# A change to a kernel

A Trainium2 kernel in raw Bass. Each change is traced through the code before it is run; then its result is given, and at the end why.

## The inputs

From the reference program:

~~~python
kernel_name = 'mk_gnn_preln_d2_gnn_r32_10fe89'
~~~

The reference program's inputs, by name, type and shape:

~~~text
x: float32 [50000, 128]
src: int32 [50000]
dst: int32 [50000]
edge_attr_64: float32 [50000, 64]
L0_gnn_Wq: float32 [128, 128]
L0_gnn_bq: float32 [128]
L0_gnn_Wk: float32 [128, 128]
L0_gnn_bk: float32 [128]
L0_gnn_Wv: float32 [128, 128]
L0_gnn_bv: float32 [128]
L0_gnn_Wskip: float32 [128, 128]
L0_gnn_bskip: float32 [128]
L1_gnn_W_kernel: float32 [128, 256]
L1_gnn_W_bias: float32 [256]
L1_gnn_We_kernel: float32 [64, 128]
L1_gnn_We_bias: float32 [128]
~~~

## The kernel

This version passes the check below. Parts that the changes do not touch are left out, as marked.

~~~python
from contextlib import ExitStack
import numpy as np
import concourse.bass as bass
from concourse import mybir
from concourse.alu_op_type import AluOpType as ALU
F32 = mybir.dt.float32
BF16 = mybir.dt.bfloat16
I32 = mybir.dt.int32
ACT = mybir.ActivationFunctionType
AX_X = mybir.AxisListType.X
N, D, E, HEADS, DE = 50000, 128, 50000, 4, 64
CH = D // HEADS
NODES = 100
TILES = N // NODES
WIN = 128
B = 10
BATCHES = TILES // B
BH = B * HEADS
EPS = 1e-5
BIG = 3.0e38
SCALE = 1.0 / float(np.sqrt(CH))
ROWS = 125
EROWS = E // ROWS
# ... lines 24 to 29 stand in the diff
RSQRT_BITS = float(0x5F3759DF)
NEWTON = 3
STAT_STEPS = 4 + 3 * NEWTON + 1
NEVER = 2.0 * TILES
PARTS = (slice(0, 112), slice(112, ROWS))
FOURS = ((0, 4), (4, 8), (8, 10))
HALVES = ((0, 5), (5, 10))
N_ITEM = 8
ITEM = {"h0": 1, "h1": 2, "q0": 3, "q1": 4, "m0": 5, "q2": 6, "m1": 7, "m2": 8}
# ... lines 39 to 45 left out
def wait(eng, sem, value):
    if value > 0:
        eng.wait_ge(sem, value)
# ... lines 49 to 54 left out
def real(k):
    return 0 <= k < BATCHES
def build(nc, x, edges, ea, Wq, bq, Wk, bk, Wv, bv, Ws, bs, W1, b1, We, be, out):
    x1 = nc.dram_tensor("x1_rows", (N, XW), F32, kind="Internal").ap()
    kv_rows = nc.dram_tensor("kv_rows", (N, 2 * D), F32, kind="Internal").ap()
    stat_rows = nc.dram_tensor("stat_rows", (N, 2), F32, kind="Internal").ap()
    seg_rows = nc.dram_tensor("seg_rows", (TILES, SEG), F32, kind="Internal").ap()
    starts_dram = nc.dram_tensor("window_starts", (2 * TG, ROWS), I32, kind="Internal").ap()
    with ExitStack() as ctx:
# ... lines 64 to 67 left out
        def sem(name):
            return ctx.enter_context(nc.semaphore(name))
# ... lines 70 to 83 left out
        kv_raw = sb("kv", [128, 4 * B * 2 * D])
        xn_raw = sb("xn", [128, 5 * B * D])
        xo_raw = sb("xo", [128, 4 * B * XW])
        hT_raw = sb("hT", [128, 3 * B * NODES])
        q_raw = sb("q", [128, 2 * B * D])
        mT_raw = sb("memberT", [128, 2 * B * WIN])
        mem_raw = sb("member", [128, 3 * B * NODES])
        vw_raw = sb("vw", [128, B * D])
        prod_raw = sb("prod", [128, B * D])
        hn_raw = sb("hn", [128, B * D])
        kvs = kv_raw[:].rearrange("e (s t c) -> e s t c", s=4, t=B)
        xn = xn_raw[0:NODES, :].rearrange("n (s t c) -> n s t c", s=5, t=B)
        xo = xo_raw[0:NODES, :].rearrange("n (s t c) -> n s t c", s=4, t=B)
        hnT = hT_raw[:].rearrange("c (s t n) -> c s t n", s=3, t=B)
# ... lines 98 to 101 left out
        prod = prod_raw[:].rearrange("e (t c) -> e t c", t=B)
# ... lines 103 to 105 left out
        fmax = sb("fmax", [BH, WIN])
        smax = sb("smax", [BH, WIN])
        dl = sb("dl", [BH, WIN])
        er = sb("er", [BH, WIN])
        fsum = sb("fsum", [BH, WIN])
        tot = sb("tot", [BH, WIN])
        tot_e = sb("tot_e", [BH, WIN])
        rtot = sb("rtot", [BH, WIN])
        wr = sb("wr", [BH, WIN])
        st = sb("st", [128, 2, 2 * B, 6])
        ssum = sb("ssum", [128, 2 * B])
        sdif = sb("sdif", [128, 2 * B])
        svar = sb("svar", [128, 2 * B])
        sd2 = sb("sd2", [128, 2 * B])
        sv2 = sb("sv2", [128, 2 * B])
        var = sb("var", [128, 2 * B])
        guess = sb("guess", [128, 2, 2 * B], I32)
        nwt = sb("nwt", [128, 2, 2 * B])
        nstat = sb("nstat", [NODES, 2, TILES])
        pstat = sb("pstat", [ROWS, PB * B, 2])
# ... lines 126 to 132 stand in the diff
        xs1 = kv_raw[:, 0:4 * B * XW].rearrange("e (s t c) -> e s t c", s=4, t=B)
        eaw = kv_raw[:, 4 * B * XW:4 * B * (XW + EW)].rearrange("e (s t c) -> e s t c", s=4, t=B)
        xn1 = xn_raw[0:NODES, 0:4 * B * XW].rearrange("n (s t c) -> n s t c", s=4, t=B)
        y1 = xo_raw[0:NODES, 0:4 * B * D].rearrange("n (s t c) -> n s t c", s=4, t=B)
        hn1 = hn
        hs1 = vw
        haT = hT_raw[:, 0:4 * 4 * NODES].rearrange("c (s t h n) -> c s t h n", s=4, t=2, h=2)
        aeT = mT_raw[0:EW + 1, 0:4 * 5 * NODES].rearrange("c (s t n) -> c s t n", s=4, t=5)
        heads_i = xo_raw[0:1, 0:400].bitcast(I32)
        heads_f = xo_raw[0:1, 400:800]
        cmp1 = xo_raw[0:ROWS, 800:2400].rearrange("r (g e) -> r g e", g=TG)
        row_e = xo_raw[0:ROWS, 2400:3400].bitcast(I32).rearrange("r (g e) -> r g e", g=TG)
        cmp2 = xo_raw[0:ROWS, 3400:3900].rearrange("r (g e) -> r g e", g=TG)
        all_e = xo_raw[0:ROWS, 3900:4700].bitcast(I32)
        falls = xo_raw[0:ROWS, 4700:5100]
        thr = sb("thr", [ROWS, TG])
        cnt1 = sb("cnt1", [ROWS, TG])
        row_f = sb("row_f", [ROWS, TG])
        row_i = sb("row_i", [ROWS, TG], I32)
        cnt2 = sb("cnt2", [ROWS, TG])
        lo_f = sb("lo_f", [ROWS, TG])
        st_f = sb("st_f", [ROWS, 2 * TG])
        st_p = sb("st_p", [ROWS, TG], I32)
        st_i = sb("st_i", [2 * TG, ROWS], I32)
# ... lines 157 to 163 left out
        long_count_f = sb("long_count_f", [1, 1])
        long_count = sb("long_count", [1, 1], I32)
        next_long = sb("next_long", [1, TILES], I32)
        first_chunk = sb("first_chunk", [1, TILES], I32)
        end_chunk = sb("end_chunk", [1, TILES], I32)
        win_i = prod_raw[0:ROWS, 0:1024].bitcast(I32).rearrange("r (g e) -> r g e", g=TG)
        src_f = vw_raw[0:ROWS, 0:512].rearrange("r (g e) -> r g e", g=TG)
        drel_f = vw_raw[0:ROWS, 512:1024].rearrange("r (g e) -> r g e", g=TG)
        cnt_f = hn_raw[0:ROWS, 0:512].rearrange("r (g e) -> r g e", g=TG)
# ... lines 173 to 179 stand in the diff
            return q_raw[0:rows, first:first + width]
        taken = [0]
        lt_xn = spare(NODES, XW)
        lt_xs = spare(ROWS, XW)
        lt_hn = spare(NODES, D)
        lt_hs = spare(ROWS, D)
        lt_hnT = spare(128, NODES)
        lt_hsT = spare(128, ROWS)
        lt_member = spare(ROWS, NODES)
# ... lines 189 to 217 left out
        const_load = sem("const_load")
        const_made = sem("const_made")
        bias_step = sem("bias_step")
        bias_placed = sem("bias_placed")
        search = sem("search")
        heads_load = sem("heads_load")
        heads_spread = sem("heads_spread")
        rows_gather = sem("rows_gather")
        starts_turned = sem("starts_turned")
        starts_out = sem("starts_out")
        starts_in = sem("starts_in")
        zeroed = sem("zeroed")
        all_edges_load = sem("all_edges_load")
        list_step = sem("list_step")
        falls_summed = sem("falls_summed")
        windows_in = sem("windows_in")
        idx_step = sem("idx_step")
        idx_turned = sem("idx_turned")
        idx_all = sem("idx_all")
        seg_out = sem("seg_out")
        stat_out = sem("stat_out")
        stat_in = sem("stat_in")
        stat_turned = sem("stat_turned")
        stat_ready = sem("stat_ready")
        ones_set = sem("ones_set")
        long_done = [sem("L0_long_done"), sem("L1_long_done")]
        class Table:
# ... lines 245 to 251 stand in the diff
                self.hT = s("h_turned")
                self.hT_sb = s("h_turned_copied")
                self.kv = s("kv_ready")
                self.kv_sb = s("kv_copied")
                self.stored = [s("kv_stored0"), s("kv_stored1")]
        class Attend:
            def __init__(self):
                def s(name):
                    return sem("L0_" + name)
# ... lines 261 to 263 left out
                self.relu = s("relu_done")
# ... lines 265 to 280 left out
        class Message:
            def __init__(self):
                def s(name):
                    return sem("L1_" + name)
                self.xs = [[s(f"gathered{n}_{h}") for h in range(2)] for n in range(4)]
# ... lines 286 to 288 left out
                self.relu = s("relu_done")
# ... lines 290 to 296 left out
        class LongTiles:
            def __init__(self, n):
                def s(name):
                    return sem(f"L{n}_long_{name}")
                self.n = n
                self.rows = s("rows_loaded")
                self.edges = s("edges_loaded")
# ... lines 304 to 316 left out
        P, A, R = Table(), Attend(), Message()
        S0, S1 = LongTiles(0), LongTiles(1)
        block = ctx.enter_context(nc.Block())
        dst_rows = edges.rearrange("(r c) two -> r (c two)", c=ROWS)
# ... lines 321 to 327 left out
        def long_tiles(eng, S, before, chunk, after):
            stored_all(eng, S.n)
            eng.wait_ge(list_step, 13)
            count = eng.value_load(long_count[0:1, 0:1], min_val=0, max_val=TILES)
            cursor = eng.alloc_register(f"L{S.n}_cursor_{eng.engine.name}")
            chunks = eng.alloc_register(f"L{S.n}_chunks_{eng.engine.name}")
            eng.reg_mov(cursor, 0)
            eng.reg_mov(chunks, 1)
            for primed, by in S.first[eng.engine.name]:
                eng.sem_inc(primed, by)
            with eng.If(count > 0):
                with eng.Fori(1, count + 1) as i:
                    tile = eng.value_load(next_long[0:1, bass.ds(eng.snap(cursor), 1)], min_val=0, max_val=TILES - 1)
                    first = eng.value_load(first_chunk[0:1, bass.ds(tile, 1)], min_val=0, max_val=EROWS - 1)
                    end = eng.value_load(end_chunk[0:1, bass.ds(tile, 1)], min_val=1, max_val=EROWS)
                    if before:
                        before(i, tile, eng.snap(chunks))
                    with eng.Fori(first, end) as c:
                        if chunk:
                            chunk(c, tile, eng.snap(chunks))
                        eng.reg_add(chunks, chunks, 1)
                    if after:
                        after(i, tile, eng.snap(chunks))
                    eng.reg_mov(cursor, tile + 1)
# ... lines 352 to 361 stand in the diff
                for r in PARTS:
                    sp.dma_start(rows[r, :, :], kvp[r, b % 2, :, :]).then_inc(P.stored[b % 2], 16)
            def stats_out(g):
                sp.wait_ge(P.stat, STAT_STEPS * 5 * (g + 1))
                nodes = stat_rows[ROWS * NODES * g:ROWS * NODES * (g + 1), :]
                with nc.allow_non_contiguous_dma(reason="80 bytes a run, once"):
                    sp.dma_start(nodes.rearrange("(b p t) s -> p b (t s)", b=B, t=B),
                                 pstat[:, 100 * g:100 * (g + 1), :].rearrange("p (b t) s -> p b (t s)", b=B)
# ... lines 370 to 375 stand in the diff
                table_load(b)
            for j, w in enumerate((Wq, Wk, Wv, Ws)):
                sp.dma_start(w0[:, j, :], w).then_inc(const_load, 16)
            for j, b in enumerate((bk, bv)):
                sp.dma_start(kvb[:, j * D:(j + 1) * D], b.partition_broadcast(128)).then_inc(const_load, 16)
            with nc.allow_non_contiguous_dma(reason="400 words, once"):
                sp.dma_start(heads_i, edges.rearrange("(r c) two -> r c two", c=ROWS)[:, 0, 1:2]
                             .rearrange("r o -> o r")).then_inc(heads_load, 16)
# ... lines 384 to 389 stand in the diff
            for j, b in enumerate((bq, bk, bv, bs)):
                sp.dma_start(brow[:, j, :], b.rearrange("(o n) -> o n", o=1)).then_inc(const_load, 16)
            sp.dma_start(brow[:, 4:6, :].rearrange("o j n -> o (j n)"),
                         b1.rearrange("(o n) -> o n", o=1)).then_inc(const_load, 16)
            sp.dma_start(berow[:], be.rearrange("(o n) -> o n", o=1)).then_inc(const_load, 16)
            sp.dma_start(all_e, edges.rearrange("(r c) two -> r (c two)", c=EROWS)).then_inc(all_edges_load, 16)
            sp.wait_ge(list_step, 1)
            with nc.allow_non_contiguous_dma(reason="a word a partition, once"):
                sp.dma_start(next_e[0:ROWS - 1, :], edges.rearrange("(r c) two -> r c two", c=EROWS)[1:ROWS, 0, 1:2]
# ... lines 399 to 402 left out
            def starts_trip():
                sp.wait_ge(search, 9)
                sp.dma_start(starts_dram, st_i[:]).then_inc(starts_out, 16)
                sp.wait_ge(starts_out, 16)
                sp.dma_start(starts[0:1, 0:2 * TILES], starts_dram.rearrange("(o g) r -> o (g r)", o=1)
                             ).then_inc(starts_in, 16)
            def segments_out():
                sp.wait_ge(idx_step, 5)
# ... lines 411 to 425 stand in the diff
                    stats_out(3)
            stats_in(3)
            def nodes(k, j):
                if j == 0:
                    wait(sp, A.xo, 3 * (k - 4))
                    if k == 0:
                        sp.wait_ge(list_step, 13)
                first = B * NODES * k + 2 * NODES * j
                rows = x[first:first + 2 * NODES, :].rearrange("(t n) c -> n t c", n=NODES)
                sp.dma_start(xn[:, k % 5, 2 * j:2 * j + 2, :], rows).then_inc(A.xn[k % 5], 16)
            def after(k, j):
                if j == 1:
                    wait(sp, A.prod, min(3 * k + 2, 3 * BATCHES))
# ... lines 439 to 444 left out
            def segments(k):
                wait(sp, A.soft, N_SOFT * (k - 1))
                if k == 0:
                    sp.wait_ge(seg_out, 16)
                rows = seg_rows[B * k:B * (k + 1), :].unsqueeze(1).to_broadcast([B, HEADS, SEG])
                sp.dma_start(segk[:, k % 2, :], rows).then_inc(A.seg[k % 2], 16)
            def store(m):
                sp.wait_ge(A.stat, STAT_STEPS * (m + 1))
# ... lines 453 to 464 stand in the diff
                        nodes(k + 4, j)
                    if j == 1 and k >= 3 and k % 2 == 1:
                        store((k - 3) // 2)
                    if j == 3 and k >= 1 and real(k + 1):
                        segments(k + 1)
            def long_rows(S, table, width):
                def before(i, tile, n):
                    sp.wait_ge(S.dve_tile, i * T_DVE[S.n])
                    sp.sem_inc(S.go, 1)
                    sp.dma_start(lt_xn[:, 0:width], table[bass.ds(tile * NODES, NODES), :]).then_inc(S.rows, 16)
                return before
            def long_edges(S):
                def chunk(c, tile, n):
                    sp.wait_ge(S.dve, n * C_DVE[S.n])
                    sp.sem_inc(S.go, 1)
                    sp.dma_start(chunk_e[:], edges[bass.ds(c * ROWS, ROWS), :]).then_inc(S.edges, 16)
                    if S is S1:
                        sp.dma_start(lt_ea[:, 0:DE], ea[bass.ds(c * ROWS, ROWS), :]).then_inc(S.feat, 16)
                return chunk
            def long_store(S, to, width):
                def after(i, tile, n):
                    sp.wait_ge(S.dve_tile, i * T_DVE[S.n] + T_DVE[S.n])
                    sp.sem_inc(S.go, 1)
                    sp.dma_start(to[bass.ds(tile * NODES, NODES), :], lt_xo[:, 0:width]).then_inc(S.stored, 16)
# ... lines 489 to 501 stand in the diff
                    sp.dma_start(eaw[:, k % 4, t, 0:DE], ea[bass.ds(start, WIN), :]).then_inc(R.ea[k % 4], 16)
            def nodes1(k, j):
                if j == 0:
                    wait(sp, R.y, 3 * (k - 3))
                first = B * NODES * k + 2 * NODES * j
                rows = x1[first:first + 2 * NODES, :].rearrange("(t n) c -> n t c", n=NODES)
                sp.dma_start(xn1[:, k % 4, 2 * j:2 * j + 2, :], rows).then_inc(R.xn[k % 4], 16)
            def store1(k):
# ... lines 510 to 526 stand in the diff
        @block.gpsimd
        def _(pool):
            pool.memset(ones[:], 1.0).then_inc(const_made, 1)
            pool.memset(ident[:], 0.0).then_inc(const_made, 1)
            pool.iota(iota[:], pattern=[[1, NODES]], base=0, channel_multiplier=0,
                      allow_small_or_imprecise_dtypes=True).then_inc(const_made, 1)
            pool.iota(thr[:], pattern=[[ROWS * NODES, TG]], base=0, channel_multiplier=NODES,
                      allow_small_or_imprecise_dtypes=True).then_inc(const_made, 1)
            pool.iota(tile_no, pattern=[[1, TILES]], base=0, channel_multiplier=0,
# ... lines 536 to 541 left out
            def search_rows():
                pool.wait_ge(search, 4)
                for g in range(TG):
# ... lines 545 to 547 left out
            def window_pairs():
                pool.wait_ge(search, 8)
                for g in range(TG):
                    pool.indirect_dma_start(out=win_i[:, g, :], out_offset=None, in_=edges,
# ... lines 552 to 562 left out
            pool.wait_ge(idx_all, 3)
            for p in range(2):
                pool.wait_ge(P.stored[p], 32 * (PB // 2))
            for k in range(BATCHES):
                gathers(k)
            def long_gather(S, table, width):
                def chunk(c, tile, n):
                    pool.wait_ge(S.edges, n * 16)
# ... lines 571 to 578 left out
            def gathers1(k):
                wait(pool, R.relu, 2 * B * (k - 3))
# ... lines 581 to 585 left out
            for k in range(BATCHES):
# ... lines 587 to 589 left out
        def _(dve):
            dve.memset(next_e[:], E).then_inc(list_step, 1)
# ... lines 592 to 596 left out
            dve.memset(st[:], 0.0).then_inc(zeroed, 1)
# ... lines 598 to 601 left out
            def stat_math(n, src, rstd, shift, c, r=128):
# ... lines 603 to 615 left out
                    return dve.scalar_tensor_tensor(shift, ssum[0:r, c], -0.5, rstd, ALU.mult, ALU.mult)
                m = (n - 4) // 3
                y = guess[0:r, m % 2, c].bitcast(F32)
                if (n - 4) % 3 == 0:
                    return dve.tensor_tensor(nwt[0:r, 0, c], y, y, ALU.mult)
                if (n - 4) % 3 == 1:
                    return dve.scalar_tensor_tensor(nwt[0:r, 1, c], nwt[0:r, 0, c], -0.5, var[0:r, c],
                                                    ALU.mult, ALU.mult)
                better = guess[0:r, (m + 1) % 2, c].bitcast(F32) if m < NEWTON - 1 else rstd
# ... lines 625 to 634 stand in the diff
                if n == 0:
                    dve.wait_ge(P.bn, 2 * (m + 1))
                wait(dve, P.stat, STAT_STEPS * m + n)
                cols = slice(2 * B * m, 2 * B * (m + 1))
                stat_math(n, st[0:ROWS, m % 2, :, :], pstat[:, cols, 0], pstat[:, cols, 1], slice(0, 2 * B), ROWS
                          ).then_inc(P.stat, 1)
            def table_rows(b, j):
                n = 5 * b + j
                dve.wait_ge(P.kv, n + 1)
                if n < 5:
                    dve.wait_ge(const_load, 16 * 15)
                if j == 0:
                    wait(dve, P.stored[b % 2], 32 * (b // 2))
                dve.tensor_tensor(kvp[:, b % 2, 2 * j:2 * j + 2, :],
                                  banks[2 + n % 4][0:ROWS, :].rearrange("p (t c) -> p t c", t=2),
                                  kvb[0:ROWS, :].unsqueeze(1).to_broadcast([ROWS, 2, 2 * D]), ALU.add
                                  ).then_inc(P.kv_sb, 1)
# ... lines 652 to 654 left out
            def search_first():
                dve.wait_ge(heads_spread, 1)
                for g in range(TG):
# ... lines 658 to 664 left out
            def search_second():
                dve.wait_ge(rows_gather, 16 * TG)
                for g in range(TG):
# ... lines 668 to 674 left out
                dve.tensor_scalar(st_f[:, 0:TG], lo_f[:], float(E - WIN), None, ALU.min)
                dve.tensor_scalar(st_p[:], lo_f[:], float(E - WIN), None, ALU.min)
                dve.tensor_copy(st_f[:, TG:2 * TG], lo_f[:]).then_inc(search, 1)
            def search_end():
                dve.wait_ge(starts_turned, 1)
                dve.tensor_copy(st_i[:], banks[6][0:2 * TG, 0:ROWS]).then_inc(search, 1)
# ... lines 681 to 695 left out
            def order_falls():
# ... lines 697 to 703 left out
                dve.memset(starts[0:1, 2 * TILES:2 * TILES + 1], E)
            def list_long_tiles():
# ... lines 706 to 716 left out
                dve.tensor_scalar(is_long, run_len, float(WIN), unsorted[:, 0:1], ALU.is_gt, ALU.max
# ... lines 718 to 732 left out
            def window_rows():
                dve.wait_ge(windows_in, 16 * TG)
                dve.tensor_copy(src_f, win_i[:, :, 0::2])
                for g in range(TG):
# ... lines 737 to 740 left out
                dve.tensor_tensor(fresh[:, :, 1:WIN], drel_f[:, :, 1:WIN], drel_f[:, :, 0:WIN - 1], ALU.not_equal
# ... lines 742 to 747 left out
                for g in range(TG):
                    ins = dve.tensor_tensor_scan(deg_f[:, g, :], seg_t[:, g, 1, 0:WIN], cnt_f[:, g, :], 0.0,
# ... lines 750 to 752 left out
                for g in range(TG):
                    ins = dve.tensor_tensor_scan(cnt_f[:, g, ::-1], seg_t[:, g, 0, 1:WIN + 1][:, ::-1],
                                                 deg_f[:, g, ::-1], -BIG, ALU.add, ALU.max)
                ins.then_inc(idx_step, 1)
            def window_cols(n):
                dve.wait_ge(idx_turned, n + 1)
                to = (src_all, drel_all, wdeg_all)[n]
                src = banks[6 + n % 2][:, 0:TILES]
                if n < 2:
                    ins = dve.tensor_copy(to[:], src)
                else:
                    ins = dve.tensor_scalar(to[:], src, 1.0, None, ALU.max)
                ins.then_inc(idx_all, 1)
            def stats_cols(g):
                dve.wait_ge(stat_turned, g + 1)
                dve.tensor_copy(nstat[:, :, ROWS * g:ROWS * (g + 1)],
# ... lines 769 to 808 stand in the diff
                if m == 1:
                    order_falls()
                if m == 2:
                    dve.wait_ge(const_made, 7)
                    search_first()
                if m == 4:
                    search_second()
                if m == 5:
# ... lines 817 to 832 left out
                if m == PAIRS:
                    stats_cols(3)
            def members(k, part):
                first, last = ((0, 4), (4, B))[part]
                dve.wait_ge(idx_all, 3)
# ... lines 838 to 860 left out
            def soft_step(k, n):
# ... lines 862 to 869 left out
                add_row, keep_row = segk[:, k % 2, 0:WIN + 1], segk[:, k % 2, WIN + 1:SEG]
                if n == 0:
                    ins = dve.tensor_tensor_scan(fmax[:], add_row[:, 0:WIN], banks[5][0:BH, 0:WIN], -BIG,
                                                 ALU.add, ALU.max)
                elif n == 1:
                    ins = dve.tensor_tensor_scan(smax[:, ::-1], add_row[:, 1:WIN + 1][:, ::-1], fmax[:, ::-1], -BIG,
                                                 ALU.add, ALU.max)
                elif n == 2:
                    wait(dve, A.exp, k)
                    ins = dve.tensor_tensor(dl[:], banks[5][0:BH, 0:WIN], smax[:], ALU.subtract)
                elif n == 3:
                    ins = dve.tensor_tensor_scan(fsum[:], keep_row[:, 0:WIN], er[:], 0.0, ALU.mult, ALU.add)
                elif n == 4:
                    ins = dve.tensor_tensor_scan(tot[:, ::-1], add_row[:, 1:WIN + 1][:, ::-1], fsum[:, ::-1], -BIG,
# ... lines 884 to 910 left out
            def x1_stats(k, g):
# ... lines 912 to 914 left out
                if g == 0:
                    wait(dve, A.stat, STAT_STEPS * (m - 2) + 1)
                    if m < 2:
                        dve.wait_ge(P.stat, STAT_STEPS * PAIRS)
                for t in range(first, last):
                    ins = dve.bn_stats(st[0:NODES, m % 2, B * (k % 2) + t, :], xo[:, 2 * (m % 2) + k % 2, t, 0:D])
                if g == 2:
                    ins.then_inc(A.bn, 1)
            def x1_stat_step(m, n):
# ... lines 924 to 927 left out
                stat_math(n, st[0:NODES, m % 2, :, :], both[:, :, :, D].rearrange("n s t -> n (s t)"),
                          both[:, :, :, D + 1].rearrange("n s t -> n (s t)"), slice(0, 2 * B), NODES
                          ).then_inc(A.stat, 1)
            def step0(k):
                this, prev, nxt = real(k), real(k - 1), real(k + 1)
                m = (k - 3) // 2
                turn = k % 2 == 1 and 0 <= m < BATCHES // 2
                def stats(*numbers):
                    for n in numbers:
                        if turn:
                            x1_stat_step(m, n)
                if this:
                    scores(k, 0)
                stats(0)
                if this:
                    scores(k, 1)
                stats(1)
                if prev:
                    soft_step(k - 1, 0)
                stats(2)
                if prev:
                    soft_step(k - 1, 1)
                stats(3)
                if prev:
                    soft_step(k - 1, 2)
                stats(4)
                if nxt:
                    members(k + 1, 0)
                stats(5)
                if prev:
                    soft_step(k - 1, 3)
                stats(6)
                if prev:
                    soft_step(k - 1, 4)
                stats(7)
                if prev:
                    soft_step(k - 1, 5)
                stats(8)
                if prev:
                    soft_step(k - 1, 6)
                stats(9)
                if prev:
                    soft_step(k - 1, 7)
                stats(10)
                if this:
                    scores(k, 2)
                stats(11)
                if prev:
                    weigh(k - 1)
                stats(12)
                if this:
                    head_sums(k)
                stats(13)
                if nxt:
# ... lines 982 to 989 left out
            for k in range(-1, BATCHES + 2):
                step0(k)
            def members1(k, first, last):
                if first == 0:
                    wait(dve, R.ae, 2 * (k - 2))
                    wait(dve, R.ha, 5 * (k - 2))
                    if k < 3:
                        dve.wait_ge(A.agg, 3 * BATCHES)
# ... lines 998 to 1027 left out
            def step1(k):
                this, prev, nxt = real(k), real(k - 1), real(k + 1)
# ... lines 1030 to 1032 left out
                if nxt:
# ... lines 1034 to 1039 left out
                if nxt:
# ... lines 1041 to 1043 left out
                if nxt:
# ... lines 1045 to 1048 left out
                if nxt:
# ... lines 1050 to 1052 left out
                if nxt:
# ... lines 1054 to 1056 left out
            def long_node_stats(S):
                def before(i, tile, n):
                    base = i * T_DVE[S.n]
                    dve.wait_ge(S.rows, i * 16)
                    if S is S0:
                        dve.bn_stats(lt_st[0:NODES, 0, :], lt_xn[:, 0:D]).then_inc(S.dve_tile, 1)
# ... lines 1063 to 1071 left out
                return before
            def long_members(S, tile, n):
                base = n * C_DVE[S.n]
                dve.wait_ge(S.edges, n * 16)
# ... lines 1076 to 1079 left out
            def long_chunk0(c, tile, n):
# ... lines 1081 to 1085 left out
                dve.bn_stats(lt_st[0:ROWS, 1, :], lt_xs[:, 0:D]).then_inc(S.dve, 1)
# ... lines 1087 to 1124 left out
            def long_finish0(i, tile, n):
# ... lines 1126 to 1138 left out
                dve.bn_stats(lt_st[0:NODES, 0, :], lt_xo[:, 0:D]).then_inc(S.dve_tile, 1)
# ... lines 1140 to 1153 left out
            dve.wait_ge(A.vw, BATCHES)
            dve.memset(eaw[:, :, :, DE:DE + 1], 1.0).then_inc(ones_set, 1)
            dve.wait_ge(A.qe, 3 * BATCHES)
# ... lines 1157 to 1159 left out
            dve.wait_ge(long_done[0], 1)
            dve.wait_ge(ones_set, 2)
            for k in range(BATCHES + 1):
                step1(k)
            long_tiles(dve, S1, long_node_stats(S1), long_chunk1, long_finish1)
        @block.scalar
        def _(act):
            def table_relu(b, t):
                if t == 0:
# ... lines 1169 to 1175 stand in the diff
                first, last = FOURS[g]
                act.wait_ge(P.hT, n + 1)
                wait(act, P.kv, table_used(n - 4))
                nc.scalar.copy(hpT[:, n % 4, 0:(last - first) * ROWS], banks[n % 2][:, 0:(last - first) * ROWS]
                               ).then_inc(P.hT_sb, 1)
            act.wait_ge(const_made, 7)
            for b in range(PB + 1):
                for t in range(B):
                    if b < PB:
# ... lines 1185 to 1187 left out
                    if t == 5 and b < PB:
                        table_turned(b, 0)
                    if t == 9 and b < PB:
                        table_turned(b, 1)
            def relu(k, t):
# ... lines 1193 to 1200 left out
                nc.scalar.activation(hn[:, t, :], xn[:, k % 5, t, :], ACT.Relu,
                                     scale=nstat[:, 0, n:n + 1], bias=nstat[:, 1, n:n + 1]).then_inc(A.relu, 1)
# ... lines 1203 to 1215 left out
            def copy_member(k, g):
# ... lines 1217 to 1219 left out
                nc.scalar.copy(memberT[:, k % 2, first:last, :],
                               banks[(1, 0, 1)[g]][0:NODES, 0:(last - first) * WIN]
                               .rearrange("n (t e) -> n t e", e=WIN)).then_inc(A.evac, 1)
# ... lines 1223 to 1225 left out
            def relus(k, first, last):
                for t in range(first, last):
                    if real(k):
                        relu(k, t)
            def step0(k):
                nxt = real(k + 1)
                if nxt:
# ... lines 1233 to 1237 left out
                if nxt:
                    copy_q(k + 1, 0)
                relus(k + 2, 1, 3)
                if nxt:
                    copy_q(k + 1, 1)
                relus(k + 2, 3, 4)
                if nxt:
                    copy_member(k + 1, 0)
                relus(k + 2, 4, 5)
                if nxt:
                    copy_q(k + 1, 2)
                relus(k + 2, 5, 8)
                if nxt:
                    copy_member(k + 1, 1)
                relus(k + 2, 8, 9)
                if nxt:
                    copy_member(k + 1, 2)
                relus(k + 2, 9, 10)
            for k in range(-2, BATCHES + 1):
                step0(k)
            def relu1(k, t):
# ... lines 1259 to 1264 left out
                nc.scalar.activation(hn1[:, t, :], xn1[:, k % 4, t, 0:D], ACT.Relu,
                                     scale=xn1[:, k % 4, t, D:D + 1], bias=xn1[:, k % 4, t, D + 1:XW]
                                     ).then_inc(R.relu, 1)
                nc.scalar.activation(hs1[:, t, :], xs1[:, k % 4, t, 0:D], ACT.Relu,
                                     scale=xs1[:, k % 4, t, D:D + 1], bias=xs1[:, k % 4, t, D + 1:XW]
                                     ).then_inc(R.relu, 1)
            def long_turned_rows(S):
                def before(i, tile, n):
# ... lines 1273 to 1275 left out
                    else:
                        act.wait_ge(S.dve_tile, i * T_DVE[1] + 2)
                        act.wait_ge(S.rows, i * 16)
                        scale, bias = lt_xn[:, D:D + 1], lt_xn[:, D + 1:XW]
                    nc.scalar.activation(lt_hn, lt_xn[:, 0:D], ACT.Relu, scale=scale, bias=bias
# ... lines 1281 to 1286 left out
                return before
            def long_chunk0(c, tile, n):
                act.wait_ge(S0.dve, n * C_DVE[0] + (STAT_STEPS + 4))
                nc.scalar.activation(lt_hs, lt_xs[:, 0:D], ACT.Relu, scale=lt_rstd[0:ROWS, 1:2],
# ... lines 1291 to 1299 left out
            def long_chunk1(c, tile, n):
                act.wait_ge(S1.dve, n * C_DVE[1] + 2)
                act.wait_ge(S1.gathered, n * 16)
                nc.scalar.activation(lt_hs, lt_xs[:, 0:D], ACT.Relu, scale=lt_xs[:, D:D + 1],
# ... lines 1304 to 1309 left out
            for k in range(BATCHES):
# ... lines 1311 to 1314 left out
        def _(pe):
            def table_turn(b, g):
                n = 3 * b + g
                first, last = FOURS[g]
                pe.wait_ge(P.relu, B * b + last)
                wait(pe, P.hT_sb, n - 1)
                for t in range(first, last):
                    ins = nc.tensor.transpose(banks[n % 2][:, (t - first) * ROWS:(t - first + 1) * ROWS],
                                              hp[:, b % 2, t, :], ident[0:ROWS, 0:ROWS])
                ins.then_inc(P.hT, 1)
            def table_project(b, g):
                first, last = FOURS[g]
                pe.wait_ge(P.hT_sb, 3 * b + g + 1)
                for t in range(first, last):
                    n = 5 * b + t // 2
                    if t % 2 == 0:
                        wait(pe, P.kv_sb, n - 3)
# ... lines 1332 to 1334 left out
                    if t % 2 == 1:
                        ins.then_inc(P.kv, 1)
            def turn_starts():
                pe.wait_ge(search, 8)
                nc.tensor.transpose(banks[6][0:2 * TG, 0:ROWS], st_f[:], ident[0:ROWS, 0:ROWS]
                                    ).then_inc(starts_turned, 1)
            def turn_windows(n):
                pe.wait_ge(idx_step, 8)
                if n == 0:
                    pe.wait_ge(search, 9)
                if n == 1:
                    pe.wait_ge(list_step, 4)
                if n == 2:
                    pe.wait_ge(idx_all, 1)
                for g in range(TG):
                    ins = nc.tensor.transpose(banks[6 + n % 2][:, g * ROWS:(g + 1) * ROWS],
                                              (src_f, drel_f, cnt_f)[n][:, g, :], ident[0:ROWS, 0:ROWS])
                ins.then_inc(idx_turned, 1)
            def turn_stats(g):
                pe.wait_ge(stat_in, 16 * (g + 1))
                pe.wait_ge(idx_all, 3)
                wait(pe, stat_ready, g - 1)
                for n in range(2):
                    ins = nc.tensor.transpose(banks[7 - g % 2][0:NODES, n * ROWS:(n + 1) * ROWS],
                                              stat_t[:, g, :, n], ident[0:ROWS, 0:ROWS])
                ins.then_inc(stat_turned, 1)
            pe.wait_ge(const_made, 7)
            pe.wait_ge(const_load, 16 * 15)
            for b in range(PB):
                if b == 2:
                    pe.wait_ge(search, 1)
                    nc.tensor.matmul(banks[6][0:ROWS, 0:EROWS], ones[0:1, 0:ROWS], heads_f, start=True, stop=True
                                     ).then_inc(heads_spread, 1)
                if b == 6:
                    pe.wait_ge(list_step, 3)
                    nc.tensor.matmul(banks[7][0:1, 0:1], falls_any[:], ones[0:ROWS, 0:1], start=True, stop=True
                                     ).then_inc(falls_summed, 1)
                if b == 10:
                    turn_starts()
                if b == 15:
                    turn_windows(0)
# ... lines 1376 to 1384 stand in the diff
                table_turn(b, 0)
                if b > 0:
                    table_project(b - 1, 2)
                table_turn(b, 1)
                table_project(b, 0)
                table_turn(b, 2)
                table_project(b, 1)
            table_project(PB - 1, 2)
# ... lines 1393 to 1395 left out
            def turn_h(k, i):
                first, last = HALVES[i]
                pe.wait_ge(A.relu, B * k + last)
                wait(pe, A.evac, N_ITEM * (k - 1) + ITEM[("m1", "m2")[i]])
                if k == 0:
                    pe.wait_ge(P.hT_sb, 3 * PB)
# ... lines 1402 to 1405 left out
            def project_q(k, g):
                first, last = FOURS[g]
                pe.wait_ge(A.evac, N_ITEM * k + ITEM[("h0", "h1", "q0")[g]])
                if g == 0:
                    wait(pe, A.evac, N_ITEM * (k - 1) + ITEM["q2"])
                    if k == 0:
                        pe.wait_ge(P.kv_sb, 5 * PB)
# ... lines 1413 to 1420 left out
            def turn_member(k, g):
# ... lines 1422 to 1424 left out
                for t in range(first, last):
                    ins = nc.tensor.transpose(banks[(1, 0, 1)[g]][0:NODES, (t - first) * WIN:(t - first + 1) * WIN],
# ... lines 1427 to 1439 left out
            def turn_alpha(k):
                pe.wait_ge(A.alpha, k + 1)
                wait(pe, A.vw, k)
                nc.tensor.transpose(banks[5][0:BH, 0:WIN], alpha[:], ident[:]).then_inc(A.aT, 1)
# ... lines 1444 to 1446 left out
            def skip(k, g):
# ... lines 1448 to 1450 left out
                if a < 2:
                    pe.wait_ge(idx_all, 3)
# ... lines 1453 to 1469 left out
            def step0(k):
                this, prev, nxt = real(k), real(k - 1), real(k + 1)
                if nxt:
# ... lines 1473 to 1477 left out
                if nxt:
# ... lines 1479 to 1491 left out
                if nxt:
# ... lines 1493 to 1496 left out
            for k in range(-1, BATCHES + 1):
# ... lines 1498 to 1508 left out
            def rows_sum(k, j):
                n = 5 * k + j
                pe.wait_ge(R.relu, 2 * B * k + 4 * j + 4)
# ... lines 1512 to 1518 left out
            def project1(k, g):
# ... lines 1520 to 1525 left out
                for t in range(first, last):
                    to = ps[0:NODES, (t - first) * D:(t - first + 1) * D]
                    s = (5 * k + t // 2) % 4
                    nc.tensor.matmul(to, haT[:, s, t % 2, 0, :], w1[:, 0:D], start=True, stop=False)
                    nc.tensor.matmul(to, haT[:, s, t % 2, 1, :], w1[:, D:2 * D], start=False, stop=False)
                    ins = nc.tensor.matmul(to, aeT[:, (2 * k + t // 5) % 4, t % 5, :], weaug[0:EW + 1, 0:D],
# ... lines 1532 to 1548 left out
            def long_rows_projected(S):
                def before(i, tile, n):
# ... lines 1551 to 1557 left out
                    for to, w, b in targets:
                        nc.tensor.matmul(to[0:NODES, 0:D], lt_hnT, w, start=True, stop=False)
                        last = nc.tensor.matmul(to[0:NODES, 0:D], ones_b[:, 0:NODES], bsplit[:, b:b + D],
                                                start=False, stop=True)
                    last.then_inc(S.pe_tile, 1)
                return before
# ... lines 1564 to 1597 left out
            for k in range(BATCHES + 1):
                step1(k)
            long_tiles(pe, S1, long_rows_projected(S1), long_chunk1, None)
_ORDER = ["x", "edges", "edge_attr_64", "L0_gnn_Wq", "L0_gnn_bq", "L0_gnn_Wk", "L0_gnn_bk", "L0_gnn_Wv", "L0_gnn_bv",
          "L0_gnn_Wskip", "L0_gnn_bskip", "L1_gnn_W_kernel", "L1_gnn_W_bias", "L1_gnn_We_kernel", "L1_gnn_We_bias"]
def kernel(**inputs):
# ... lines 1604 to 1606 left out
    arrays["edges"] = np.stack([arrays.pop("src"), arrays.pop("dst")], axis=1)
    nc = bacc.Bacc("TRN2", target_bir_lowering=False, num_devices=1)
    ins = {f"in_{n}": arrays[n] for n in _ORDER}
# ... lines 1610 to 1614 left out
~~~

## The check

Each version is built for the chip and then run in the instruction-level simulator with its race detector on. The run must end, and the outputs must be finite and agree with the reference within bounds. A version can fail by a data race, a semaphore race, a deadlock, NaN or inf, wrong values, a read of memory that it has not written, or a refusal by the build. The simulator fills memory that was never written with NaN and refuses most reads of bytes that still belong to an earlier tile. The race detector takes semaphore waits and drains, with what follows from them, as order. Queue order serves between TensorE's matmuls and transposes, except in the row-tile case below; on another engine it does not order a compute instruction's write after an earlier compute instruction's read, whatever the distance. It also counts as data races, when nothing orders them, two engines on one PSUM bank and 32-partition quadrant, reads included; two matmuls from different row tiles of one tiling mode into one bank and quadrant; and two Pool instructions in which different Q7 cores both read or both write the same 16 partitions, the cores being counted from each operand's start partition. A wait on an engine's compute instruction covers its earlier compute instructions. Most reads of SBUF or PSUM bytes last written under another tensor's name are refused, padding included.

## Change 1, to the kernel above

~~~diff
--- before.py
+++ after.py
@@ -24,6 +24,7 @@
 TG = TILES // ROWS
 XW = D + 2
 PB = 40
+X_SLOTS = 6
 PAIRS = PB // 2
 SEG = 2 * (WIN + 1)
 EW = DE + 1
@@ -126,7 +127,8 @@
         src_all = sb("src_all", [128, TILES], I32)
         drel_all = sb("drel_all", [128, TILES])
         wdeg_all = sb("wdeg_all", [128, TILES])
-        xp = kv_raw[0:ROWS, 0:4 * B * D].rearrange("p (s t c) -> p s t c", s=4, t=B)
+        xp_low = kv_raw[0:ROWS, 0:4 * B * D].rearrange("p (s t c) -> p s t c", s=4, t=B)
+        xp_high = hT_raw[0:ROWS, 0:2 * B * D].rearrange("p (s t c) -> p s t c", s=2, t=B)
         kvp = kv_raw[0:ROWS, 4 * B * D:].rearrange("p (s t c) -> p s t c", s=2, t=B)
         hp = q_raw[0:ROWS, :].rearrange("p (s t c) -> p s t c", s=2, t=B)
         hpT = mT_raw[:, 0:4 * 500].rearrange("c (s n) -> c s n", s=4)
@@ -173,7 +175,10 @@
         deg_f = hn_raw[0:ROWS, 512:1024].rearrange("r (g e) -> r g e", g=TG)
         seg_t = mem_raw[0:ROWS, 1000:1000 + TG * SEG].rearrange("r (g k e) -> r g k e", g=TG, k=2)
         fresh = mem_raw[0:ROWS, 2100:2100 + TG * (WIN + 1)].rearrange("r (g e) -> r g e", g=TG)
-        stat_t = hT_raw[0:ROWS, 2000:2000 + TG * 2 * NODES].rearrange("r (g n s) -> r g n s", g=TG, s=2)
+        stat_t = prod_raw[0:ROWS, 0:TG * 2 * NODES].rearrange("r (g n s) -> r g n s", g=TG, s=2)
+        def xp(b):
+            n = b % X_SLOTS
+            return xp_low[:, n, :, :] if n < 4 else xp_high[:, n - 4, :, :]
         def spare(rows, width):
             first = taken[0]
             taken[0] += width
@@ -245,7 +250,7 @@
             def __init__(self):
                 def s(name):
                     return sem("P_" + name)
-                self.x = [s(f"x_loaded{n}") for n in range(4)]
+                self.x = [s(f"x_loaded{n}") for n in range(X_SLOTS)]
                 self.bn = s("bn_done")
                 self.stat = s("stat_step")
                 self.relu = s("relu_done")
@@ -352,10 +357,10 @@
         @block.sync
         def _(sp):
             def table_load(b):
-                wait(sp, P.relu, B * (b - 3))
+                wait(sp, P.relu, B * (b + 1 - X_SLOTS))
                 rows = x[ROWS * B * b:ROWS * B * (b + 1), :].rearrange("(p t) c -> p t c", t=B)
                 for r in PARTS:
-                    sp.dma_start(xp[r, b % 4, :, :], rows[r, :, :]).then_inc(P.x[b % 4], 16)
+                    sp.dma_start(xp(b)[r, :, :], rows[r, :, :]).then_inc(P.x[b % X_SLOTS], 16)
             def table_store(b):
                 sp.wait_ge(P.kv_sb, 5 * (b + 1))
                 rows = kv_rows[ROWS * B * b:ROWS * B * (b + 1), :].rearrange("(p t) c -> p t c", t=B)
@@ -370,6 +375,7 @@
                                  ).then_inc(stat_out, 16)
             def stats_in(g):
                 sp.wait_ge(stat_out, 16 * (g + 1))
+                sp.wait_ge(idx_all, 3)
                 nodes = stat_rows[ROWS * NODES * g:ROWS * NODES * (g + 1), :]
                 sp.dma_start(stat_t[:, g, :, :], nodes.rearrange("(r n) s -> r n s", n=NODES)).then_inc(stat_in, 16)
             for b in range(2):
@@ -384,6 +390,8 @@
             for b in range(2, 4):
                 table_load(b)
             sp.dma_start(w1[:], W1).then_inc(const_load, 16)
+            for b in range(4, X_SLOTS):
+                table_load(b)
             sp.wait_ge(zeroed, 1)
             sp.dma_start(weaug[0:DE, 0:D], We).then_inc(const_load, 16)
             sp.dma_start(weaug[DE + 1:DE + 2, 0:D], b1.rearrange("(o n) -> o n", o=1)[:, 0:D]).then_inc(const_load, 16)
@@ -411,15 +419,19 @@
                 sp.dma_start(seg_rows.rearrange("(g r) c -> r g c", r=ROWS),
                              seg_t.rearrange("r g k e -> r g (k e)")).then_inc(seg_out, 16)
             for b in range(PB):
-                if b + 4 < PB:
-                    table_load(b + 4)
+                if b + X_SLOTS < PB:
+                    table_load(b + X_SLOTS)
                 table_store(b)
                 if b == 10:
                     starts_trip()
                 if b % 10 == 0 and b > 0:
                     stats_out(b // 10 - 1)
-                if b % 10 == 1 and b > 1:
-                    stats_in(b // 10 - 1)
+                if b == 21:
+                    stats_in(0)
+                if b == 22:
+                    stats_in(1)
+                if b == 31:
+                    stats_in(2)
                 if b == 17:
                     segments_out()
                 if b == 38:
@@ -453,12 +465,19 @@
                 rows = x1[2 * B * NODES * m:2 * B * NODES * (m + 1), :].rearrange("(t n) c -> n t c", n=NODES)
                 slots = slice(2 * (m % 2), 2 * (m % 2) + 2)
                 sp.dma_start(rows, xo[:, slots, :, :].rearrange("n s t c -> n (s t) c")).then_inc(A.stored[m % 2], 16)
+            def window_registers(k):
+                _, found = nc.values_load_multi_w_load_instructions(
+                    starts[0:1, B * k:B * (k + 1)], engines=(sp.engine,), min_val=0, max_val=E - WIN,
+                    skip_runtime_bounds_check_because="counts of edges, held to E - WIN where they were made")
+                return found
             for k in range(4):
                 for j in range(5):
                     nodes(k, j)
             for k in range(2):
                 segments(k)
             for k in range(BATCHES + 2):
+                if k == BATCHES:
+                    first_windows = window_registers(0)
                 for j in range(5):
                     if real(k + 4):
                         after(k, j)
@@ -489,13 +508,10 @@
                     sp.wait_ge(S.stored, i * 16)
                     sp.sem_inc(S.go, 1)
                 return after
-            def features(k, rows):
+            def features(k, found, rows):
                 if k == 0:
                     sp.wait_ge(A.vw, BATCHES)
                 wait(sp, R.ae, 2 * (k - 3))
-                _, found = nc.values_load_multi_w_load_instructions(
-                    starts[0:1, B * k:B * (k + 1)], engines=(sp.engine,), min_val=0, max_val=E - WIN,
-                    skip_runtime_bounds_check_because="counts of edges, held to E - WIN where they were made")
                 for t, start in enumerate(found):
                     if rows and t % 2 == 0:
                         nodes1(k, t // 2)
@@ -510,17 +526,16 @@
                 sp.wait_ge(R.y, 3 * (k + 1))
                 rows = out[B * NODES * k:B * NODES * (k + 1), :].rearrange("(t n) c -> n t c", n=NODES)
                 sp.dma_start(rows, y1[:, k % 4, :, :]).then_inc(R.stored[k % 4], 16)
-            for k in range(2):
-                features(k, False)
+            features(0, first_windows, False)
             long_tiles(sp, S0, long_rows(S0, x, D), long_edges(S0), long_store(S0, x1, XW))
             sp.sem_inc(long_done[0], 1)
             sp.wait_ge(long_done[0], 1)
-            for k in range(2):
-                for j in range(5):
-                    nodes1(k, j)
+            for j in range(5):
+                nodes1(0, j)
+            features(1, window_registers(1), True)
             for k in range(BATCHES + 1):
                 if real(k + 2):
-                    features(k + 2, True)
+                    features(k + 2, window_registers(k + 2), True)
                 if real(k - 1):
                     store1(k - 1)
             long_tiles(sp, S1, long_rows(S1, x1, XW), long_edges(S1), long_store(S1, out, D))
@@ -625,10 +640,10 @@
                 return dve.scalar_tensor_tensor(better, nwt[0:r, 1, c], 1.5, y, ALU.add, ALU.mult)
             def table_stats(b, first, last):
                 if first == 0:
-                    dve.wait_ge(P.x[b % 4], 32 * (b // 4 + 1))
+                    dve.wait_ge(P.x[b % X_SLOTS], 32 * (b // X_SLOTS + 1))
                     wait(dve, P.stat, STAT_STEPS * (b // 2 - 2) + 1)
                 for t in range(first, last):
-                    ins = dve.bn_stats(st[0:ROWS, (b // 2) % 2, B * (b % 2) + t, :], xp[:, b % 4, t, :])
+                    ins = dve.bn_stats(st[0:ROWS, (b // 2) % 2, B * (b % 2) + t, :], xp(b)[:, t, :])
                 if last == B:
                     ins.then_inc(P.bn, 1)
             def table_stat_step(m, n):
@@ -769,40 +784,36 @@
                                 banks[7 - g % 2][0:NODES, 0:2 * ROWS].rearrange("n (s r) -> n s r", s=2)
                                 ).then_inc(stat_ready, 1)
             def table_pair(m):
-                now, before = m < PAIRS, m > 0
-                def rows(b, *pairs):
-                    for j in pairs:
-                        if before:
-                            table_rows(2 * m - 2 + b, j)
+                now, nxt = m >= 0, m + 1 < PAIRS
+                def rows(b, j):
+                    if now:
+                        table_rows(2 * m + b, j)
+                def stats(b, first, last):
+                    if nxt:
+                        table_stats(2 * m + 2 + b, first, last)
                 def steps(first, last):
                     for n in range(first, last):
-                        if now:
-                            table_stat_step(m, n)
+                        if nxt:
+                            table_stat_step(m + 1, n)
+                stats(0, 0, B)
                 rows(0, 0)
-                if now:
-                    table_stats(2 * m, 0, 5)
+                stats(1, 0, 5)
                 rows(0, 1)
-                if now:
-                    table_stats(2 * m, 5, B)
+                stats(1, 5, B)
                 rows(0, 2)
-                if now:
-                    table_stats(2 * m + 1, 0, 5)
+                steps(0, 3)
                 rows(0, 3)
-                if now:
-                    table_stats(2 * m + 1, 5, B)
+                steps(3, 6)
                 rows(0, 4)
-                steps(0, 3)
+                steps(6, 9)
                 rows(1, 0)
-                steps(3, 6)
+                steps(9, 12)
                 rows(1, 1)
-                steps(6, 9)
-                rows(1, 2)
-                steps(9, 12)
-                rows(1, 3)
                 steps(12, STAT_STEPS)
-                rows(1, 4)
+                for j in range(2, 5):
+                    rows(1, j)
             for m in range(PAIRS + 1):
-                table_pair(m)
+                table_pair(m - 1)
                 if m == 0:
                     search_heads()
                     split_biases()
@@ -1169,7 +1180,7 @@
                     act.wait_ge(P.stat, STAT_STEPS * (b // 2 + 1))
                     wait(act, P.hT, 3 * (b - 1))
                 n = B * b + t
-                nc.scalar.activation(hp[:, b % 2, t, :], xp[:, b % 4, t, :], ACT.Relu,
+                nc.scalar.activation(hp[:, b % 2, t, :], xp(b)[:, t, :], ACT.Relu,
                                      scale=pstat[:, n, 0:1], bias=pstat[:, n, 1:2]).then_inc(P.relu, 1)
             def table_turned(b, g):
                 n = 3 * b + g
@@ -1376,9 +1387,9 @@
                     turn_windows(1)
                 if b == 18:
                     turn_windows(2)
-                if b == 22:
+                if b == 24:
                     turn_stats(0)
-                if b == 25:
+                if b == 27:
                     turn_stats(1)
                 if b == 35:
                     turn_stats(2)
~~~

### Trace

1. The hunks in order.
- `X_SLOTS = 6` is added.
- `xp` splits into `xp_low` (kv_raw, 4 slots) and `xp_high` (hT_raw, columns 0:2560).
- `stat_t` moves from hT_raw 2000:2800 to prod_raw 0:800, and `xp(b)` picks the slot.
- `P.x` has six semaphores.
- `table_load` waits on `B * (b + 1 - X_SLOTS)` and uses six slots.
- `stats_in` gains `wait_ge(idx_all, 3)`.
- Loads 4 and 5 are issued early.
- The SP table loop loads b + 6. `stats_in(0)`, `(1)`, `(2)` move from b = 11, 21, 31 to b = 21, 22, 31.
- `window_registers` is split out; the first set is read at k == BATCHES.
- `features` takes `found`; batch 1 moves behind the long tiles.
- `table_stats` follows the new slots.
- `table_pair` is reindexed and its interleave changed.
- The ACT relu reads `xp(b)`.
- PE `turn_stats(0)` moves from b = 22 to 24, and `(1)` from 25 to 27.

2. Shapes. TG = 500/125 = 4. `xp_high` needs 2*10*128 = 2560 of hT_raw's 3*10*100 = 3000 columns. `stat_t` needs 4*2*100 = 800 of prod_raw's 1280. All are views of SBUF tensors under the same names as before, and DMA, VectorE and ScalarE may all access SBUF. Space does not grow; six semaphores replace four.

3. Slot reuse of xp. Load b writes slot b % 6, last used by batch b - 6.
- The wait is `P.relu >= 10*(b-5)`: b = 6 gives 10, which is batch 0 finished; b = 39 gives 340, batch 33 finished.
- The DVE reads of that slot precede `P.stat`, for which the relu itself waits.
- `P.x[b % 6] >= 32*(b//6+1)`: b = 6 waits for 64, two loads of two parts each. The second load starts after batch 0's relu, which lies behind the wait for 32.
- Closed by `wait(sp, P.relu, B * (b + 1 - X_SLOTS))`.

4. Does hnT overwrite `xp_high` too early? Batches 34 and 35 use slots 4 and 5 last, with 28 and 29 before them. PE `turn_h(0, ...)` has `pe.wait_ge(P.hT_sb, 3 * PB)`, an ACT increment issued after the table relus of those batches. The copy to hnT follows that transpose. The copy's own lines are left out; the printed PE wait gives the needed order as far as it can be seen.

5. `stat_t` in prod_raw. `win_i` occupies columns 0:1024. It is read in `window_rows`, before the index columns that raise `idx_all` to 3. The new `sp.wait_ge(idx_all, 3)` therefore covers those reads. Layer 0 products on DVE come after `stats_cols(3)`, which waits for `stat_turned` 4, the last PE read. This place closes.

6. `table_pair(m - 1)`: does the new order stall?
- In trip m = 0 only the stats of pair 0 run, then 14 steps.
- In trip m = 1, rows of batches 0 and 1 interleave with stats of 2 and 3. Row (1,4) of batch 1 needs `table_project(1, 2)`, which PE issues in b = 2 after `table_turn(2, 0)`. That turn needs batch 2's relu, hence all 14 steps of pair 1. `steps(12, STAT_STEPS)` runs before `rows(1, 2)`, so it is satisfied.
- In the last trip, m = 20, `nxt` is false and rows 38 and 39 run alone.
- The stats of pair m need loads 2m and 2m + 1, issued at SP trip 2m - 5 at the latest. That trip lies behind the store of batch 2m - 6, whose rows DVE has finished. The interleave closes.

7. `turn_stats` placement against DVE. `stats_cols(0)` to `(2)` are called in left-out lines 817 to 832, so whether PE's later trips 24 and 27 still meet them cannot be settled from the printed code. It is not counted.

8. Semaphore `stat_out`. The lines are `stats_out(g)`: `.then_inc(stat_out, 16)`, and `stats_in(g)`: `sp.wait_ge(stat_out, 16 * (g + 1))`. Only one semaphore serves all groups.
- Old SP order: out(0) at b = 10, wait 16 at b = 11, out(1) at b = 20, wait 32 at b = 21, and so on. Each DMA was waited for before the next was issued.
- New SP order: out(0) at b = 10, out(1) at b = 20 (`b % 10 == 0 and b > 0`), then wait 16 at b = 21.
- Does anything between b = 10 and b = 20 wait for out(0)? `table_load` waits on `P.relu`, `table_store` on `P.kv_sb`, `starts_trip` on `search` and `starts_out`, and `stats_out(1)` on `P.stat`. The left-out remainder of `segments_out` opens with `idx_step`. No printed wait names `stat_out`.
- So both DMAs may be in flight, and value 16 can be met by increments of either one.
- The Trainium skill's DMA page states this hazard. Up to 16 engines each add 1, completion is not FIFO per issuing engine, and two DMAs in flight on one semaphore can fill each other's count.
- The wait for 16 at b = 21 therefore no longer proves that group 0 reached `stat_rows`, although `stats_in(0)` reads it.

9. Does real time separation of ten batches count as order? No. Order comes from semaphore waits, and here none on `stat_out` stands between the two DMAs. The new `idx_all` wait does not help: its chain runs through the index work, not through the completion of `stats_out(0)`.

10. Semaphore `stat_in`, the same question. PE `turn_stats(0)` waits `stat_in >= 16`, now at PE b = 24.
- SP issues in(0) at b = 21 and in(1) at b = 22. Before in(1), SP waits `P.kv_sb` 115, the rows of batch 22. Those need `table_project(22, 2)`, which PE issues in trip 23, before `turn_stats(0)`.
- So in(1) may be issued while PE's wait for 16 is still ahead, and its increments can meet that wait.
- In the old code in(1) followed `P.kv_sb` 110, which needs `table_project(21, 2)`. PE issued that in trip 22, after its old `turn_stats(0)`. The order held then and is lost now.
- in(2) at b = 31 follows `P.kv_sb` 160, behind `turn_stats(1)` at PE trip 27, so that pair is ordered.

11. The remaining hunks.
- `window_registers(0)` is read at SP trip k = 500, after `list_step` 13, so `starts` is written.
- `nodes1(0, j)` comes first, then `features(1, window_registers(1), True)` loads batch 1's rows. Every x1 read stays behind `long_done[0]`, and the `R.xn` slots 0 and 1 each receive five loads.
- Batch 1's `R.ea` loads go to slot 1, after batch 0 passed the `A.vw` wait. This closes.

12. Weighing. The slots, the moved `stat_t` and the DVE order hold up. Moving `stats_in(0)` behind `stats_out(1)` leaves two unwaited DMAs on `stat_out` ahead of a wait for 16. That follows from SP's own program order on every schedule, and it is met first, at SP b = 21. The same fault on `stat_in` follows at b = 22. The forecast is a semaphore race.

Verdict before the run: it fails with a semaphore race (chance of passing: 6 in 100).

### Result

The version failed with a semaphore race.

~~~text
SemaphoreRace: SP (I-230) waits for semaphore $120 stat_out >= 16, which can be met by SP (I-158) (incremented it to 16) and also by SP (I-222) (incremented it to 32): on hardware the wait may pass after either.
~~~

## Trying a fix

Step 8 found it: I-230 is `stats_in(0)`'s wait for 16; I-158 and I-222 are `stats_out(0)` and `stats_out(1)`. Each out must await its predecessor. Step 10's `stat_in` slip needs the same, in `stats_in`, where every group is covered.

~~~diff
--- before.py
+++ after.py
@@ -369,4 +369,5 @@
             def stats_out(g):
                 sp.wait_ge(P.stat, STAT_STEPS * 5 * (g + 1))
+                wait(sp, stat_out, 16 * g)
                 nodes = stat_rows[ROWS * NODES * g:ROWS * NODES * (g + 1), :]
                 with nc.allow_non_contiguous_dma(reason="80 bytes a run, once"):
@@ -377,4 +378,5 @@
                 sp.wait_ge(stat_out, 16 * (g + 1))
                 sp.wait_ge(idx_all, 3)
+                wait(sp, stat_in, 16 * g)
                 nodes = stat_rows[ROWS * NODES * g:ROWS * NODES * (g + 1), :]
                 sp.dma_start(stat_t[:, g, :, :], nodes.rearrange("(r n) s -> r n s", n=NODES)).then_inc(stat_in, 16)
~~~

Each DMA on `stat_out` or `stat_in` is now issued only after the previous group's full count, so its increments follow those that the earlier wait counted. The new waits depend only on DMAs already issued and should close no cycle. The remaining risk is a hidden stall: the `stats_cols` calls stand in left-out lines, and PE now reaches `turn_stats` later. Passing is likely. Chance of passing: 85 in 100.

The patched version passed the check.

The run confirms that the patched version passes, though not on a chip. The patch cures the fault and keeps the change's later reads. Two of SP's added waits give new order: `stats_out(1)` for group 0's store, and `stats_in(1)` for group 0's load. For groups 2 and 3 earlier waits already gave this order. The `stat_in` line was not tested alone. The forecast's stall, a guess at left-out lines, did not occur.

## Why change 1 failed

The deciding rule is that an increment a `>=` wait did not count is safe when ordered after that wait, or after the increments it counted; ordered after neither and able to fill their count, as here, it races. It is the race check's rule, and the Trainium skill's DMA page gives the hardware reason: two DMAs in flight on one semaphore can fill each other's count. Before the change, `stats_in(0)` at b = 11 waited ahead of `stats_out(1)`.

A chip could be harmed. By that page's rule a 125-row copy uses 5 engines, and the sequencer posts the other 11 counts at once. Two such copies in flight give 22 before any data lands, so on `stat_in` `turn_stats(0)` could read stale `stat_t`. On `stat_out` the page gives an order: an increment lands only after every earlier write from its engine. Before `stats_out(1)` is issued, `table_rows(20, 0)` has waited on `P.stored[0]` for 112-row stores issued after `stats_out(0)`, which use all 16 engines. By that rule group 0 has landed first. Not run on a chip.

The trace in hindsight. The forecast was right, and step 8 decided it with the true cause. Step 11 is false in "at SP trip k = 500": `BATCHES = TILES // B` is 500 // 10 = 50, so the registers are read at k = 50; its conclusion does not depend on that number. Step 8 is false in calling the remainder of `segments_out` left out: it stands in the diff as one `dma_start` with no wait on `stat_out`, so the step's conclusion holds. Steps 8 and 9 hold for the wait on `stat_out`, as the message shows; by the page's order of increments, given above, group 0's store does have a completion order.

Step 10's second fault, on `stat_in`, holds by the code but no message names it. The patched version lacks it: `stats_in(1)` issues its DMA only after `stat_in` has reached 16, so its increments follow those that `turn_stats(0)` counts.

Step 7's doubt rested on left-out lines; the passing run settles it for the simulator. Step 4's hnT copy, step 5's `window_rows` order and step 11's "`starts` is written" also lean on left-out lines, and the same run shows no fault there.

To carry over. When a change moves a semaphore wait later in an engine's program, list every DMA that increments that semaphore and may now be issued before the wait. If a second DMA may now precede a wait meant for the first, and nothing orders it after the first one's completion, the count no longer tells which one landed.
